# A change to a kernel

A Trainium2 kernel in raw Bass. Each change is traced through the code before it is run; then its result is given, and at the end why.

## The inputs

From the reference program:

~~~python
kernel_name = 'mk_xattn_ffn_d2_seqx_r4_a445f1'
~~~

The reference program's inputs, by name, type and shape:

~~~text
x: float32 [16, 128, 256]
ctx_1024: float32 [16, 128, 256]
mask_BxS2_if1: int32 [16, 128]
L0_xattn_igate_w: float32 [8, 768]
L0_xattn_igate_b: float32 [8]
L0_xattn_fgate_w: float32 [8, 768]
L0_xattn_fgate_b: float32 [8]
L0_xattn_ln_scale: float32 [256]
L0_ffn_w_gate: int32 [768, 256]
L0_ffn_w_up: int32 [768, 256]
L0_ffn_w_down: int32 [256, 768]
L1_xattn_W: float32 [256, 256]
L1_xattn_diagonal: float32 [256]
L1_ffn_w1_w: float32 [1024, 256]
L1_ffn_w1_s: float32 [1024]
L1_ffn_w2_w: float32 [1024, 256]
L1_ffn_w2_s: float32 [1024]
L1_ffn_h1_w: float32 [1024, 1024]
L1_ffn_h1_s: float32 [1024]
L1_ffn_h2_w: float32 [1024, 1024]
L1_ffn_h2_s: float32 [1024]
L1_ffn_w3_w: float32 [256, 1024]
L1_ffn_w3_s: float32 [256]
~~~

## The kernel

This version passes the check below. Parts that the changes do not touch are left out, as marked.

~~~python
from contextlib import ExitStack
import concourse.bass as bass
from concourse import mybir
from concourse.alu_op_type import AluOpType as ALU
ACT = mybir.ActivationFunctionType
F32 = mybir.dt.float32
F32R = mybir.dt.float32r
BF16 = mybir.dt.bfloat16
I32 = mybir.dt.int32
U16 = mybir.dt.uint16
AX = mybir.AxisListType
P = 128
NB, S, D = 16, 128, 256
NH, DH = 8, 32
KD = D // P
Q = 4
# ... lines 17 to 23 left out
UN = 2 * Q
RA = 3 + 3 * Q
ZP = 2
RZ = ZP + ZP * Q
MOVES = 16 * 2 * ZP
# ... lines 29 to 35 left out
A2 = 6
# ... lines 37 to 48 left out
class Chain:
# ... lines 50 to 56 left out
    def settle_apart(self):
        self.settle()
        self.eng.sem_inc(self.sem, 1)
        self.n += 1
    def start_apart(self):
        self.eng.sem_inc(self.sem, 1)
# ... lines 63 to 65 left out
def two_layers(nc, x_in, ctx_in, ctxT_in, mask_in, gw_in, gb_in, lns_in, l0gu_in, l0d_in, xaw_in, diag_in,
# ... lines 67 to 79 left out
    with es:
# ... lines 81 to 177 left out
        NR = NH * Q
        gi = place(g3, "gi", [NR, S], F32)
        gf = place(g3, "gf", [NR, S], F32)
        gb = place(g3, "gb", [NR, 2], F32)
        fab = place(g3, "fab", [NR, S], F32)
        fmn = place(g3, "fmn", [NR, S], F32)
        fl = place(g3, "fl", [NR, S], F32)
        one_r = place(g3, "one_r", [NR, S], F32)
        cs = place(g3, "cs", [NR, S], F32)
        Z = place(g3, "Z", [NR, 2, S], F32)
        zp = place(g3, "zp", [NR, ZP, 2, S], F32R)
        Er = place(g3, "Er", [NR, S], F32)
        assert g3[0] <= spill_at
        b3 = [r2b[0]]
        hB = place(b3, "hB", [P, 2, MB, GT], F32R)
        silB = place(b3, "silB", [P, 2, GT], F32)
        hfB = place(b3, "hfB", [P, 2, GT], F32)
        assert a3[0] <= b3[0]
        ET = place(b3, "ET", [P, 2, NR], F32)
        assert b3[0] <= nc.sbuf_usable_end, b3[0]
        ps = es.enter_context(nc.psum_tensor("ps", [P, 8, GT], F32))
        TR, EX, QK, PV = 0, 2, 4, 6
        GB, UB, OB = 2, 4, 6
        PJ, SCB, ATB = 2, 4, 5
        names = """x_first x_second x_rest ident_ld gw_ld consts mask_ld mask_free hi_ld
            raw_here raw_seen hnm_ready hve_ready lns_ready gw_lo gw_cast const_set mv_ready rstd_ready xn_ready tr_done xhi_done xlo_done x_free
            khi_done klo_done gate_done gate_copied gate_moved ab_ready ln_ready ncs_ready er_ready z_ready
            z_moved er_turned et_ready expo_done d_ready qk_done c_ready pv_done pv_used hstat_ready hrs_ready
# ... lines 206 to 212 stand in the diff
        ring_ld = [sem(f"ring_ld{i}") for i in range(RING)]
        ctxT_ld = [sem(f"ctxT_ld{i}") for i in range(2)]
        v_ld = [sem(f"v_ld{i}") for i in range(2)]
        Cts = (Ct, CtB)
        def out_slot(q):
            return ps[:, (OB, OB + 1, UB, UB + 1)[q], 0:D]
        def tr_bank(c):
            return ps[:, TR + c, :]
        def part_made(eng, part):
            if part == 0:
                eng.wait_ge(s["dve_a2"], A2)
            else:
                eng.wait_ge(s["z_ready"], 1)
        def row_of(u, part):
# ... lines 227 to 236 stand in the diff
            sp.dma_start(x[:, 0:Q, :], x_in[0:Q].rearrange("b s d -> s b d")).then_inc(s["x_first"], 16)
            sp.dma_start(graw[:, :, :], gw_in).then_inc(s["gw_ld"], 16)
            sp.dma_start(kstA[:, :, :], ctxT_in[:, :, 0:GT]).then_inc(ctxT_ld[0], 16)
            sp.dma_start(idf[:, :], ident_in).then_inc(s["ident_ld"], 16)
            sp.dma_start(gb[:, :], gb_in).then_inc(s["consts"], 16)
            sp.dma_start(tri_b[:, :], tri_in[:, 0, :]).then_inc(s["tri_ld"], 16)
            sp.dma_start(x[:, Q:2 * Q, :], x_in[Q:2 * Q].rearrange("b s d -> s b d")).then_inc(s["x_second"], 16)
            sp.dma_start(lns[:, :], lns_in.partition_broadcast(P)).then_inc(s["consts"], 16)
            sp.dma_start(s3[:, :], s3_in.partition_broadcast(P)).then_inc(s["consts"], 16)
            sp.dma_start(scol[:, :, :], s_cols_in).then_inc(s["consts"], 16)
            sp.dma_start(diag[:, :], diag_in).then_inc(s["consts"], 16)
            sp.wait_ge(s["klo_done"], 1)
            sp.dma_start(kstA[:, :, :], ctxT_in[:, :, GT:2 * GT]).then_inc(ctxT_ld[1], 16)
            def values(g, u):
                sp.dma_start(V[:, u, :, 0:D], ctx_in[bass.ds(Q * g, Q)].rearrange("b t d -> t b d"))\
                    .then_inc(v_ld[u], 16)
            def queries_in(g, u, q):
                if q == 0:
                    sp.wait_ge(s["xlo_done"], KD * (g + 1))
                    sp.wait_ge(s["xhi_done"], KD * (g + 1))
                sp.wait_ge(s["qk_done"], UN * g + 2 * q + 2)
                for j in range(Q):
                    sp.dma_start(Qb[DH * j:DH * j + DH, q % 2, :, :, j, :].bitcast(F32),
                                 xT[DH * j:DH * j + DH, u, :, :, q * S:(q + 1) * S].bitcast(F32))\
                        .then_inc(qb_ld[q % 2], 16)
            def gates_in(g):
                sp.wait_ge(s["gate_copied"], g + 1)
                sp.dma_start(gi[:, :], gsb[0:NH, :].rearrange("h (q t) -> h q t", q=Q)).then_inc(s["gate_moved"], 16)
# ... lines 265 to 273 stand in the diff
            sp.wait_ge(s["qb0_set"], 1)
            values(0, 0)
            sp.wait_ge(s["gate_copied"], 1)
            sp.dma_start(gi[:, :], gsb[0:NH, :].rearrange("h (q t) -> h q t", q=Q)).then_inc(s["gate_moved"], 16)
            queries_in(0, 0, 0)
            for g in range(2, G):
                sp.dma_start(x[:, Q * g:Q * g + Q, :], x_in[Q * g:Q * g + Q].rearrange("b s d -> s b d"))\
                    .then_inc(s["x_rest"], 16)
            sp.wait_ge(s["rows_set0"], 2)
            for part in range(ZP):
                part_made(sp, part)
                sp.dma_start(row_of(0, part), zp[:, part, 0, :].bitcast(F32)).then_inc(s["z_moved"], 16)
            queries_in(0, 0, 1)
            with sp.Fori(0, 2) as i:
                for u in range(2):
                    g = 2 * i + u
                    gn = g + 1 if u == 0 else G // 2
                    with sp.If(i < 1):
                        sp.wait_ge(s["klo_done"], 2 + u)
                        sp.dma_start(kstA[:, :, :], ctxT_in[:, :, (2 + u) * GT:(3 + u) * GT])\
                            .then_inc(ctxT_ld[u], 16)
                    queries_in(g, u, 2)
                    def early():
                        gates_in(gn)
                        sp.wait_ge(s["pv_done"], Q * g + 2)
                        values(gn, 1 - u)
                    if u == 0:
                        early()
# ... lines 302 to 310 left out
            sp.wait_ge(s["expo_done"], UN * G)
# ... lines 312 to 336 left out
            def stores(g):
                for q in range(Q):
                    sp.wait_ge(s["xD_done"], Q + Q * g + q + 1)
                    sp.dma_start(out[Q * g + q], x[:, Q * g + q, :]).then_inc(s["out_done"], 16)
            with sp.If(fl_reg > 0):
                sp.wait_ge(s["w_ld"], 48)
# ... lines 343 to 366 left out
            sp.wait_ge(s["out_done"], 16 * NB)
        @block.gpsimd
        def _(pool):
            own = [0]
            def step(ins):
                ins.then_inc(s["pool_own"], 1)
                own[0] += 1
            def settle():
                pool.wait_ge(s["pool_own"], own[0])
            nc.gpsimd.memset(sel[:, :], 0.0).then_inc(s["sel_zero"], 1)
            step(nc.gpsimd.memset(mhalf[:, :], -0.5))
            step(nc.gpsimd.memset(gw[:, :, :, :].bitcast(F32), 0.0))
            nc.gpsimd.memset(Qb[:, 0, :, :, :, :].bitcast(F32), 0.0).then_inc(s["qb0_set"], 1)
            nc.gpsimd.memset(V[:, :, :, D:], 1.0).then_inc(s["const_set"], 1)
            def inv_root(n):
                pool.wait_ge(s["mv_ready"], n + 1)
                nc.gpsimd.tensor_tensor(rstd[:, :], ve[:, :], mhalf[:, :], ALU.pow).then_inc(s["rstd_ready"], 1)
            nc.gpsimd.memset(Lr[:, :, :, :, :].bitcast(F32), -1.0).then_inc(s["lr_set"], 1)
            step(nc.gpsimd.memset(epsD[:, :], 1e-5 * D))
            settle()
            inv_root(0)
# ... lines 388 to 402 left out
            inv_root(1)
            pool.wait_ge(s["z_moved"], MOVES)
# ... lines 405 to 410 left out
                    pool.dma_start(rawx[:, bass.ds(i, 1), :], xaw_in[:, bass.ds(i, 1), :]).then_inc(s["hi_ld"], 16)
                else:
                    m = bass.ds(i * (MB // 2), MB // 2)
                    pool.dma_start(l0d[:, m, :], l0d_in[:, m, :]).then_inc(s["hi_ld"], 16)
                    pool.dma_start(rawd[:, bass.ds(i, 1), :, :].rearrange("p a m w -> p (a m) w"), l0d_in[:, m, :])\
                        .then_inc(s["hi_ld"], 16)
            pieces(0, 0)
            def lows(i):
                nc.gpsimd.tensor_tensor(xaw[:, 1, bass.ds(i, 1), :], rawx[:, bass.ds(i, 1), :],
                                        xaw[:, 0, bass.ds(i, 1), :], ALU.subtract).then_inc(s["l0_lo"], 1)
            def h_root(b, par):
                pool.wait_ge(s["hstat_ready"], b + 1)
                nc.gpsimd.tensor_tensor(hve[:, par:par + 1], hss[:, par:par + 1], epsD[:, 0:1], ALU.add)\
                    .then_inc(s["hve_ready"], 1)
                pool.wait_ge(s["hve_ready"], b + 1)
                nc.gpsimd.tensor_tensor(hrs[:, par:par + 1], hve[:, par:par + 1], mhalf[:, 0:1], ALU.pow)\
                    .then_inc(s["hrs_ready"], 1)
            with pool.Fori(0, 2) as i:
                for u in range(2):
                    g = 2 * i + u
                    gn = g + 1 if u == 0 else G // 2
                    pool.wait_ge(s["hi_ld"], 64 * (g + 1))
                    pool.sem_inc(s["raw_here"], 1)
                    if u == 0:
                        with pool.If(i > 0):
                            k_lo(G - 1, kstA[:, :, :], 1)
                            h_root(2 * Q - 1, 1)
                    else:
# ... lines 439 to 451 stand in the diff
                    h_root(Q * g + 2, 0)
            h_root(NB - 1, 1)
            inv_root(G + 2)
            pool.wait_ge(s["xA_done"], NB)
            for k in range(MD):
                pool.dma_start(h1[:, k, :], w_all_in[:, SEC_H1 + k * HD:SEC_H1 + (k + 1) * HD])\
                    .then_inc(s["h1_ld"], 16)
            for g in range(G):
                if 1 <= g < 3:
                    pool.wait_ge(s["down_done"], Q * g + 1)
                    k_lo(G + g - 1, kstC[:, g - 1, :, :], g - 1)
                if g:
                    inv_root(g + G + 2)
            pool.wait_ge(s["flag_sums"], 2)
            pool.wait_ge(s["down_done"], Q * G)
            pool.dma_start(w1[:, :, :], w_all_in[:, SEC_W1:SEC_W2].rearrange("p (k f) -> p k f", k=KD))\
                .then_inc(s["w_ld"], 16)
            pool.dma_start(w2[:, :, :], w_all_in[:, SEC_W2:SEC_W3].rearrange("p (k f) -> p k f", k=KD))\
                .then_inc(s["w_ld"], 16)
            pool.dma_start(w3[:, :, :], w_all_in[:, SEC_W3:SEC_H1].rearrange("p (k f) -> p k f", k=MD))\
                .then_inc(s["w_ld"], 16)
            with pool.Fori(0, 2) as i:
                for u in range(2):
                    g = 2 * i + u
                    with pool.If(i < 1):
                        k_lo(G + 2 + u, kstC[:, u, :, :], u)
                    for c in range(MD // G):
                        k = g * (MD // G) + c
                        pool.dma_start(h2[:, bass.ds(k, 1), :], w_all_in[:, bass.ds(k * HD + SEC_H2, HD)])\
                            .then_inc(s["h2_ld"], 16)
                    if u == 0:
                        inv_root(2 * G + g + 2)
                    else:
                        with pool.If(i < 1):
                            inv_root(2 * G + 3)
            with pool.Fori(0, 2) as i:
                for u in range(2):
                    g = 2 * i + u
                    gn = g + 1 if u == 0 else G // 2
                    if u == 0:
                        inv_root(3 * G + gn)
                    else:
                        with pool.If(i < 1):
                            inv_root(3 * G + gn)
        @block.tensor
        def _(pe):
            mm = nc.tensor.matmul
            tri_all = tri[:, :].rearrange("p (j t) -> p j t", j=1).to_broadcast([P, Q, S])
            pe.sem_inc(s["qk_done"], 4)
            pe.sem_inc(s["pv_done"], 2)
            pe.sem_inc(s["av_done"], 2 * Q)
            pe.sem_inc(s["d_out"], 1)
# ... lines 504 to 534 left out
            def turn_e(g, bank=TR + 1):
                pe.wait_ge(s["er_ready"], g + 1)
                pe.sem_inc(s["pe_own"], 1)
# ... lines 538 to 540 left out
            def expo(g, u, k):
                q, quad = k // 2, k % 2
                n = UN * g + k
                if k == 0:
# ... lines 545 to 547 left out
                    pe.wait_ge(s["z_moved"], MOVES * (g + 1))
# ... lines 549 to 554 left out
            def qk(g, u, k):
                q, quad = k // 2, k % 2
                n = UN * g + k
# ... lines 558 to 585 left out
            pe.wait_ge(s["qb0_set"], 1)
# ... lines 587 to 590 left out
            pe.wait_ge(s["idr_ready"], 1)
# ... lines 592 to 595 left out
            pe.wait_ge(s["tri_set"], 1)
            pe.wait_ge(s["lr_set"], 1)
# ... lines 598 to 600 left out
            with pe.Fori(0, 2) as i:
                for u in range(2):
                    g = 2 * i + u
                    gn = g + 1 if u == 0 else G // 2
                    more = (lambda f: f()) if u == 0 else (lambda f: if_more(pe, i, f))
                    for q in range(Q):
                        if q == Q - 1:
                            more(lambda: turn_e(gn))
                            if u == 1:
                                if_later(pe, i, flag_total)
# ... lines 611 to 614 left out
                        if q == 0:
# ... lines 616 to 620 left out
                            more(lambda: gates(gn, 1 - u))
                            pe.wait_ge(s["d_ready"], UN * g + 3)
                        else:
                            if q == 1:
                                pe.wait_ge(s["et_ready"], g + 1)
                            pv(Q * g + q - 1, u, i + 1, q - 1, UN * g + 2 * q + 2 if q < Q - 1 else None)
# ... lines 627 to 632 left out
                    else:
                        more(ahead)
            def last_pv():
                pv(NB - 1, 1, 2, Q - 1)
                pe.wait_ge(s["d_ready"], UN * G + 2)
# ... lines 638 to 652 left out
            def stage_b(general):
# ... lines 654 to 660 left out
                def two(i):
                    for u in range(2):
# ... lines 663 to 665 left out
                        for m in range(MB):
                            n = MB * g + m
                            for a, (bank, used) in enumerate(((GB, "silu_ready"), (UB, "hf_ready"))):
# ... lines 669 to 671 left out
                                if not general and n == 0:
                                    pe.wait_ge(s[("d_ready", "c_ready")[a]], UN * G + 1)
# ... lines 674 to 715 left out
            def stage_c(loop):
# ... lines 717 to 724 left out
                def two(i):
                    for u in range(2):
                        g = 2 * i + u
                        gn = g + 1 if u == 0 else G // 2
                        more = (lambda f: f()) if u == 0 else (lambda f: only_first(loop, i, f))
# ... lines 730 to 732 left out
                        if loop or g < G - 1:
                            more(lambda: keys(gn, 1 - u))
# ... lines 735 to 737 left out
                            more(lambda: queries(gn, 1 - u))
# ... lines 739 to 769 left out
            def last_group_filled():
                pe.wait_ge(s["w_ld"], 48)
# ... lines 772 to 779 left out
            def weights_here():
                pe.wait_ge(s["w_ld"], 48)
                pe.wait_ge(s["h1_ld"], 16 * MD)
                pe.wait_ge(s["h2_ld"], 16 * MD)
# ... lines 784 to 876 left out
                flag_d = stage_c(False)
                with pe.If(flag_d < 1):
                    last_group_filled()
                    stage_d(False, True)
                with pe.Else():
                    turn_al(G - 1)
                    weighted(G - 1, 1, 4)
                    stage_d(True)
            with pe.Else():
                last_pv()
                stage_b(True)
                flag_d = stage_c(True)
                with pe.If(flag_d < 1):
                    stage_d(False)
                with pe.Else():
                    stage_d(True)
        @block.scalar
        def _(act):
            fn = nc.scalar.activation
            act.sem_inc(s["flag_used"], FLAG_BUFS)
            act.sem_inc(s["d_ready"], 2)
            act.sem_inc(s["silu_ready"], 2)
            act.sem_inc(s["d_act"], 2)
            def x_hi(n, par):
                for c in range(KD):
                    act.wait_ge(s["tr_done"], n + 1)
                    fn(xT[:, par, 0, c, :], tr_bank(c), ACT.Copy).then_inc(s["xhi_done"], 1)
            def k_hi(nth, kst, par):
# ... lines 905 to 910 stand in the diff
                    .then_inc(s["hnm_ready"], 1)
                act.wait_ge(s["hnm_ready"], b + 1)
                fn(spill[:, :], flat, ACT.Square, bias=hnm[:, par:par + 1], accum_out=hss[:, par:par + 1])\
                    .then_inc(s["hstat_ready"], 1)
            def gate_copy(g, bank=TR):
                act.wait_ge(s["gate_done"], g + 1)
                fn(gsb[:, :], ps[0:2 * NH, bank, :], ACT.Copy).then_inc(s["gate_copied"], 1)
            def log_part(g):
                act.wait_ge(s["ab_ready"], g + 1)
                fn(fl[:, :], fab[:, :], ACT.Exp, scale=-1.0).then_inc(s["act_own"], 1)
                act.wait_ge(s["act_own"], g + 1)
                fn(fl[:, :], fl[:, :], ACT.Ln, bias=1.0).then_inc(s["ln_ready"], 1)
            def floor_part(g):
                act.wait_ge(s["ncs_ready"], g + 1)
                fn(Er[:, :], Er[:, :], ACT.Exp).then_inc(s["er_ready"], 1)
            def low_sum(view, to, name, over=None):
                low = view.bitcast(U16).rearrange("p (w a) -> p w a", a=2)[:, :, 0:1]
                fn((view if over is None else over).rearrange("p (w a) -> p w a", a=1), low, ACT.Copy, accum_out=to).then_inc(s[name], 1)
            def table_set(n):
                nc.scalar.add_instruction(mybir.InstLoadActFuncSet(name=nc.get_next_instruction_name(),
                                                                   engine=mybir.EngineType.Activation,
                                                                   act_func_set_id=n))
            def flag_sum():
                act.wait_ge(s["raw_seen"], G + G // 2)
                fn(facc[:, 0:2 * G], facc[:, 0:2 * G], ACT.Copy, accum_out=fsum[:, 0:1]).then_inc(s["flag_sums"], 1)
            def rows_fill(u, js):
                fn(Rr[:, u, js, :, :, :].rearrange("p j a q t -> p j (a q t)"),
                   sel[:, js].rearrange("p (j o) -> p j o", o=1).to_broadcast([P, js.stop - js.start, 2 * Q * S]),
                   ACT.Copy).then_inc(s[f"rows_set{u}"], 1)
            act.wait_ge(s["sel_zero"], 1)
            for part in range(ZP):
                r = ZP + part * Q
                act.dma_start(sel[r:r + Q, :], ident_in[0:Q, 0:Q]).then_inc(s["sel_ld"], 16)
            table_set(EXP_AND_LN)
            act.wait_ge(s["sel_ld"], 16 * ZP)
# ... lines 946 to 952 left out
            act.dma_start(gf[:, :], gsb[NH:2 * NH, :].rearrange("h (q t) -> h q t", q=Q)).then_inc(s["gate_moved"], 16)
# ... lines 954 to 957 left out
            floor_part(0)
            act.wait_ge(s["lr_set"], 1)
            for part in range(ZP):
                part_made(act, part)
                act.dma_start(columns_of(0, part), zp[:, part, 1, :].bitcast(F32)).then_inc(s["z_moved"], 16)
            with act.Fori(0, 2) as i:
                for u in range(2):
                    g = 2 * i + u
                    gn = g + 1 if u == 0 else G // 2
                    more = (lambda f: f()) if u == 0 else (lambda f: if_more(act, i, f))
                    for k in range(UN):
                        n = UN * g + k
                        quad = k % 2
                        act.wait_ge(s["expo_done"], n + 1)
                        act.wait_ge(s["c_ready"], n + 1)
                        fn(Dt[:, quad, :, :], ps[:, EX + quad, :].rearrange("p (j t) -> p j t", j=Q), ACT.Exp,
                           scale=-1.0).then_inc(s["d_ready"], 1)
                        if k == 0:
                            if u == 0:
                                with act.If(i > 0):
                                    k_hi(2, kstA[:, :, :], 1)
                            else:
                                more(lambda: k_hi(2, kstA[:, :, :], 0))
                        if k == 1:
                            more(lambda: gate_copy(gn))
                        if k == 3:
                            if u == 0:
                                with act.If(i > 0):
# ... lines 986 to 1005 stand in the diff
                            if u == 0:
                                x_hi(g + 2, u)
                                head_stats(Q * g + 2, 0)
                            else:
                                more(lambda: x_hi(3, u))
                                more(lambda: head_stats(Q + 2, 0))
            table_set(SILU)
            seen = [0]
            def look():
                n, m = seen[0], seen[0] % FLAG_BUFS
                act.wait_ge(flag_ld[m], 16 * (n // FLAG_BUFS + 1))
                low_sum(looked[m][:, :], facc[:, 2 * G + n:2 * G + n + 1], "flag_used")
                seen[0] += 1
            for g in range(G):
                for m in range(MB + 1):
                    n = MB * g + m
                    if m < MB:
                        act.wait_ge(s["gu_done"], n + 1)
                        act.wait_ge(s["hf_ready"], n + 1)
                        fn(silB[:, m % 2, :], ps[:, GB + m % 2, :], ACT.Silu, scale=SCALE_B)\
                            .then_inc(s["silu_ready"], 1)
                    if m:
                        act.wait_ge(s["hf_ready"], n + 2)
                        fn(hB[:, 0, m - 1, :], hfB[:, (m - 1) % 2, :], ACT.Copy).then_inc(s["hhi_ready"], 1)
                    if g and m in (1, 3):
                        look()
                x_hi(G + g + 1, (g + 1) % 2)
                if g == 0:
                    head_stats(NB - 2, 0)
                    act.wait_ge(s["hstat_ready"], NB - 1)
# ... lines 1036 to 1049 left out
            with act.Fori(0, 2) as i:
                for u in range(2):
                    g = 2 * i + u
                    gn = g + 1 if u == 0 else G // 2
                    more = (lambda f: f()) if u == 0 else (lambda f: if_more(act, i, f))
# ... lines 1055 to 1060 left out
                    more(lambda: relu_keys(gn))
# ... lines 1062 to 1092 left out
        def _(dve):
            v = nc.vector
            dve.sem_inc(s["c_ready"], 2)
            dve.sem_inc(s["pv_used"], 1)
            dve.sem_inc(s["hf_ready"], 2)
            dve.sem_inc(s["hlo_ready"], 2)
            dve.sem_inc(s["xB_done"], Q)
            dve.sem_inc(s["xC_done"], 2)
            dve.sem_inc(s["xD_done"], Q)
            dve.sem_inc(s["mask_free"], 1)
            dve.sem_inc(s["qrc_done"], KD)
            dve.sem_inc(s["sm_ready"], Q)
            dve.sem_inc(s["at_ready"], 1)
            dve.sem_inc(s["d_h32"], 2)
            dve.sem_inc(s["d_lo"], 2)
            def x_stats(n, b0):
                ch = Chain(dve, s["dve_prep"], 2 * Q + 1, n)
                for q in range(Q):
                    ch.step(v.bn_stats(st6[:, q, :], x[:, b0 + q, :]))
                ch.settle_apart()
                for q in range(Q):
                    ch.step(v.bn_aggr(mv[:, q, :], st6[:, q, :]))
                ch.settle()
                ch.end()
                v.tensor_scalar(ve[:, :], mv[:, :, 1], 1e-5, None, ALU.add).then_inc(s["mv_ready"], 1)
            def x_norm(n, b0):
                dve.wait_ge(s["rstd_ready"], n + 1)
                for q in range(Q):
                    last = v.tensor_scalar(xn[:, q, :], x[:, b0 + q, :], mv[:, q, 0:1], rstd[:, q:q + 1],
                                           ALU.subtract, ALU.mult)
                last.then_inc(s["xn_ready"], 1)
# ... lines 1124 to 1132 left out
            def gate_a(g):
                dve.wait_ge(s["gate_moved"], 32 * (g + 1))
                ch = Chain(dve, s["dve_a2"], A2, g)
                ch.step(v.tensor_scalar(fmn[:, :], gf[:, :], gb[:, 1:2], None, ALU.add))
                ch.settle()
                v.scalar_tensor_tensor(out=fab[:, :], in0=fmn[:, :], scalar=-1.0, in1=fmn[:, :], op0=ALU.mult,
                                       op1=ALU.max).then_inc(s["ab_ready"], 1)
                return ch
            def gate_b(g, ch):
                dve.wait_ge(s["ln_ready"], g + 1)
                ch.settle()
                ch.step(v.scalar_tensor_tensor(out=fl[:, :], in0=fmn[:, :], scalar=0.0, in1=fl[:, :],
                                               op0=ALU.min, op1=ALU.subtract))
                ch.settle()
                ch.step(v.tensor_tensor_scan(cs[:, :], one_r[:, :], fl[:, :], 0.0, ALU.mult, ALU.add))
                ch.settle()
                ch.step(v.scalar_tensor_tensor(out=Z[:, 1, :], in0=cs[:, :], scalar=gb[:, 0:1], in1=gi[:, :],
                                               op0=ALU.subtract, op1=ALU.subtract))
                ch.settle()
                ch.step(v.tensor_tensor_scan(Z[:, 0, :], Z[:, 1, :], Z[:, 1, :], BIG, ALU.min, ALU.min))
                ch.settle()
                v.tensor_tensor(Er[:, :], Z[:, 0, :], cs[:, :], ALU.subtract).then_inc(s["ncs_ready"], 1)
            def gate_c(g, ch):
                ch.step(v.tensor_copy(zp[:, 0, :, :], Z[:, :, :]))
                ch.settle()
                v.tensor_tensor(zp[:, 1, :, :], Z[:, :, :], zp[:, 0, :, :], ALU.subtract).then_inc(s["z_ready"], 1)
                ch.end()
            def floor_copy(g, par, bank=TR + 1):
                dve.wait_ge(s["er_turned"], g + 1)
                v.tensor_scalar(ET[:, par, :], ps[:, bank, 0:NR], EPS, None, ALU.add).then_inc(s["et_ready"], 1)
            def weigh(g, k):
                n, q, quad = UN * g + k, k // 2, k % 2
                dve.wait_ge(s["d_ready"], n + 3)
                dve.wait_ge(s["qk_done"], n + 5)
                dve.wait_ge(s["pv_done"], Q * g + q + 1)
                v.scalar_tensor_tensor(out=Cts[q % 2][:, quad, :, :].rearrange("p j t -> p (j t)"),
                                       in0=ps[:, QK + quad, :], scalar=RS_DH,
                                       in1=Dt[:, quad, :, :].rearrange("p j t -> p (j t)"),
                                       op0=ALU.mult, op1=ALU.mult).then_inc(s["c_ready"], 1)
            def centre(b, par):
                h = hm[:, par, :, :].rearrange("p h d -> p (h d)")
                dve.wait_ge(s["lns_ready"], 1)
                dve.wait_ge(s["hrs_ready"], b + 1)
                v.scalar_tensor_tensor(out=h, in0=h, scalar=hnm[:, par:par + 1], in1=lns[:, :],
                                       op0=ALU.add, op1=ALU.mult).then_inc(s["centred"], 1)
            def add_on(b, par):
                dve.wait_ge(s["centred"], b + 1)
                v.scalar_tensor_tensor(out=x[:, b, :], in0=hm[:, par, :, :].rearrange("p h d -> p (h d)"),
                                       scalar=hrs[:, par:par + 1], in1=x[:, b, :],
                                       op0=ALU.mult, op1=ALU.add).then_inc(s["xA_done"], 1)
            def head_norm(b, q):
# ... lines 1184 to 1191 stand in the diff
                dve.wait_ge(s["pv_done"], b + 3)
# ... lines 1193 to 1200 stand in the diff
                ch.step(v.reciprocal(den[:, 2, :, :], den[:, 1, :, :]))
                ch.settle()
                v.tensor_tensor(hm[:, q % 2, :, :].rearrange("p (a j) d -> p a j d", a=2), pvb[:, :, :, 0:DH],
# ... lines 1204 to 1209 stand in the diff
            v.memset(one_r[:, :], 1.0)
            v.memset(onec[:, :], 1.0)
            v.memset(facc[:, :], 0.0)
            v.memset(Qb[:, 1, :, :, :, :].bitcast(F32), 0.0).then_inc(s["const_set"], 1)
            dve.wait_ge(s["x_first"], 16)
            x_stats(0, 0)
            x_norm(0, 0)
            dve.wait_ge(s["ident_ld"], 16)
            v.tensor_copy(idr[:, :], idf[:, :]).then_inc(s["idr_ready"], 1)
            dve.wait_ge(s["tri_ld"], 16)
            v.tensor_copy(tri[:, :], tri_b[:, :]).then_inc(s["tri_set"], 1)
            k_lo(0, 0)
            x_lo(0, 0)
            dve.wait_ge(s["x_second"], 16)
            x_stats(1, Q)
            x_norm(1, Q)
            dve.wait_ge(s["consts"], CONSTS)
            v.tensor_scalar(diag[:, :], diag[:, :], -1.0, None, ALU.mult).then_inc(s["ndiag"], 1)
            ch = gate_a(0)
            gate_b(0, ch)
            gate_c(0, ch)
            v.tensor_scalar(lns[:, :], lns[:, :], float(D) ** 0.5, None, ALU.mult).then_inc(s["lns_ready"], 1)
            x_lo(1, 1)
            k_lo(1, 1)
            floor_copy(0, 0, PV + 1)
            with dve.Fori(0, 2) as i:
                for u in range(2):
                    g = 2 * i + u
                    gn = g + 1 if u == 0 else G // 2
                    more = (lambda f: f()) if u == 0 else (lambda f: if_more(dve, i, f))
                    last = 2 * Q - 1 if u == 0 else Q * g - 1
                    before = (lambda f: if_later(dve, i, f)) if u == 0 else (lambda f: f())
                    state = {}
                    for q in range(Q):
                        b = Q * g + q
# ... lines 1245 to 1250 stand in the diff
                                finish(last, 1 - u, Q - 1, norm=True)
                            before(close)
                            if u == 0:
                                dve.wait_ge(s["pv_used"], Q * g + 1)
                                dve.wait_ge(s["x_rest"], 16 * (G - 2))
                                x_stats(g + 2, 8 - 8 * i)
                            else:
# ... lines 1258 to 1279 stand in the diff
                    dve.wait_ge(s["xA_done"], NB)
                if g == G - 1:
                    dve.wait_ge(s["xB_done"], 2 * Q)
                if g:
                    x_stats(G + g + 1, b1)
                for m in range(MB + 1):
                    n = MB * g + m
                    if g and m == 1:
                        x_norm(G + g + 1, b1)
                    if m < MB:
                        dve.wait_ge(s["hlo_ready"], n + 1)
                        dve.wait_ge(s["silu_ready"], n + 3)
                        v.scalar_tensor_tensor(out=hfB[:, m % 2, :], in0=ps[:, UB + m % 2, :], scalar=SCALE_B,
                                               in1=silB[:, m % 2, :], op0=ALU.mult, op1=ALU.mult)\
                            .then_inc(s["hf_ready"], 1)
                    if n == 0:
                        finish(NB - 1, 1, Q - 1)
                    if m:
                        dve.wait_ge(s["hhi_ready"], n)
                        v.tensor_tensor(hB[:, 1, m - 1, :], hfB[:, (m - 1) % 2, :], hB[:, 0, m - 1, :],
                                        ALU.subtract).then_inc(s["hlo_ready"], 1)
                for q in range(Q):
                    if q == 2:
                        x_lo(G + g + 1, 1 - u)
                        if g == G - 1:
                            dve.wait_ge(s["xB_done"], 3 * Q)
                            x_stats(2 * G + 1, Q)
                    b = Q * g + q
# ... lines 1308 to 1310 left out
                    if g == 0 and q >= 2:
                        head_norm(NB + q - Q, q)
                if g == G - 1:
                    x_norm(2 * G + 1, Q)
            dve.wait_ge(s["xB_done"], NB + Q)
            dve.wait_ge(s["ndiag"], 1)
# ... lines 1317 to 1319 left out
            def add_values(g):
                dve.wait_ge(s["rrs_ready"], g + 1)
# ... lines 1322 to 1338 left out
            with dve.Fori(0, 2) as i:
                for u in range(2):
                    g = 2 * i + u
                    gn = g + 1 if u == 0 else G // 2
                    more = (lambda f: f()) if u == 0 else (lambda f: if_more(dve, i, f))
                    if u == 1:
                        if_more(dve, i, flag_two)
                        if_later(dve, i, lambda: x_lo(3 * G, 0))
                    dve.wait_ge(s["sc_done"], g + 1)
                    dve.wait_ge(s["mask_free"], g + 2)
                    dve.sem_inc(s["dve_d"], 1)
# ... lines 1350 to 1352 left out
                    more(lambda: x_lo(2 * G + g + 1, 1 - u))
# ... lines 1354 to 1356 left out
                    else:
                        more(lambda: x_stats(2 * G + 3, 3 * Q))
                    dve.wait_ge(s["at_done"], g + 1)
                    v.tensor_copy(alT[:, :, :].rearrange("p q t -> p (q t)"), ps[:, ATB, :]).then_inc(s["at_ready"], 1)
                    if u == 0:
                        x_norm(2 * G + g + 2, 8 - 8 * i)
                    else:
                        more(lambda: x_norm(2 * G + 3, 3 * Q))
                    more(lambda: scale_queries(gn))
                    more(lambda: mask(gn))
                    v.reciprocal(rrs[:, :], rsm[:, :]).then_inc(s["rrs_ready"], 1)
                    more(lambda: add_values(g))
            for i in range(2):
                for u in range(2):
# ... lines 1371 to 1387 left out
                    for idx in range(MD, 3 * MD):
# ... lines 1389 to 1394 left out
                        if L == 2 and m == 2:
                            nxt = lambda: x_norm(3 * G + gn, Q * gn)
# ... lines 1397 to 1403 left out
                        v.tensor_copy(dst[:, 0, m, :], h32[:, m % 2, :]).then_inc(s["dh_own"], 1)
                        dve.wait_ge(s["dh_own"], 2 * MD * g + idx - MD + 1)
                        v.tensor_tensor(dst[:, 1, m, :], h32[:, m % 2, :], dst[:, 0, m, :], ALU.subtract)\
                            .then_inc(s["d_lo"], 1)
                    for q in range(Q):
# ... lines 1409 to 1411 left out
                        v.tensor_tensor(ot[:, q % 2, :], out_slot(q), s3[:, :], ALU.mult)\
                            .then_inc(s["ot_ready"], 1)
                        dve.wait_ge(s["ot_ready"], b + 1)
                        v.tensor_tensor(x[:, b, :], x[:, b, :], ot[:, q % 2, :], ALU.add).then_inc(s["xD_done"], 1)
def if_later(eng, i, f):
    with eng.If(i > 0):
        f()
# ... lines 1419 to 1421 left out
def kernel(x, ctx_1024, mask_BxS2_if1, L0_xattn_igate_w, L0_xattn_igate_b, L0_xattn_fgate_w, L0_xattn_fgate_b,
# ... lines 1423 to 1436 left out
    gate_b = np.stack([np.repeat(np.asarray(b)[order], Q) for b in (L0_xattn_igate_b, L0_xattn_fgate_b)], 1)
# ... lines 1438 to 1451 left out
    arrays = {
# ... lines 1453 to 1457 left out
        "gb_in": gate_b,
# ... lines 1459 to 1478 left out
~~~

## The check

Each version is built for the chip and then run in the instruction-level simulator with its race detector on. The run must end, and the outputs must be finite and agree with the reference within bounds. A version can fail by a data race, a semaphore race, a deadlock, NaN or inf, wrong values, a read of memory that it has not written, or a refusal by the build. The simulator fills memory that was never written with NaN and refuses most reads of bytes that still belong to an earlier tile.

## Change 1, to the kernel above

~~~diff
--- before.py
+++ after.py
@@ -206,7 +206,7 @@
             flag_used flag_sums flag_tot flag_ready l0_lo gu_done silu_ready hf_ready hhi_ready hlo_ready
             down_done xA_done xB_done kr_done qr_done krc_done qrc_done sc_done sm_ready al_ready at_done at_ready
             av_done xC_done d_pre d_sil d_h32 d_hi d_lo d_act d_out xD_done
-            qb0_set ndiag rrs_ready idr_ready sel_zero sel_ld tri_ld tri_set lr_set rows_set0 rows_set1 dh_own ot_ready dve_prep dve_a2 dve_unit dve_b centred dve_d pool_own act_own out_done pe_own w_ld h1_ld h2_ld""".split()
+            qb0_set ndiag rrs_ready idr_ready sel_zero sel_ld tri_ld tri_set lr_set rows_set0 rows_set1 pieces_go dh_own ot_ready dve_prep dve_a2 dve_unit dve_b centred dve_d pool_own act_own out_done pe_own w_ld h1_ld h2_ld""".split()
         s = {n: sem(n) for n in names}
         qb_ld = [sem(f"qb_ld{i}") for i in range(2)]
         flag_ld = [sem(f"flag_ld{i}") for i in range(FLAG_BUFS)]
@@ -227,10 +227,6 @@
             return Rr[part:part + 1, u, :, :, :, :].bitcast(F32)
         def columns_of(u, part):
             return Lr[ZP + part * Q:ZP + part * Q + Q, u, :, :, :].bitcast(F32)
-        def move_rows(sp, u):
-            for part in range(ZP):
-                sp.dma_start(row_of(u, part), zp[:, part, 0, :].bitcast(F32)).then_inc(s["z_moved"], 16)
-                sp.dma_start(columns_of(u, part), zp[:, part, 1, :].bitcast(F32)).then_inc(s["z_moved"], 16)
         block = es.enter_context(nc.Block())
         @block.sync
         def _(sp):
@@ -265,9 +261,14 @@
                 sp.dma_start(gf[:, :], gsb[NH:2 * NH, :].rearrange("h (q t) -> h q t", q=Q))\
                     .then_inc(s["gate_moved"], 16)
             def lead_in(g, u):
-                sp.wait_ge(s["z_ready"], g + 1)
                 sp.wait_ge(s["rows_set1"], 2)
-                move_rows(sp, u)
+                for part in range(ZP):
+                    if part == 0:
+                        sp.wait_ge(s["dve_a2"], A2 * (g + 1))
+                    else:
+                        sp.wait_ge(s["z_ready"], g + 1)
+                    sp.dma_start(row_of(u, part), zp[:, part, 0, :].bitcast(F32)).then_inc(s["z_moved"], 16)
+                    sp.dma_start(columns_of(u, part), zp[:, part, 1, :].bitcast(F32)).then_inc(s["z_moved"], 16)
                 queries_in(g, u, 0)
                 queries_in(g, u, 1)
             sp.wait_ge(s["const_set"], 2)
@@ -439,13 +440,17 @@
                         with pool.If(i < 1):
                             k_lo(2, kstA[:, :, :], 0)
                         h_root(Q * g - 1, 1)
-                    h_root(Q * g, 0)
-                    inv_root(g + 2)
                     if u == 0:
+                        pool.wait_ge(s["gate_moved"], 32 * (g + 2))
+                        pool.sem_inc(s["pieces_go"], 1)
                         pieces(i, 1)
                     else:
                         with pool.If(i < 1):
+                            pool.wait_ge(s["gate_moved"], 32 * (g + 2))
+                            pool.sem_inc(s["pieces_go"], 1)
                             pieces(1, 0)
+                    h_root(Q * g, 0)
+                    inv_root(g + 2)
                     if u == 0:
                         lows(i)
                     h_root(Q * g + 1, 1)
@@ -905,6 +910,7 @@
                 act.wait_ge(ctxT_ld[par], 16 * nth)
                 fn(kT[:, par, 0, :, :], kst, ACT.Copy).then_inc(s["khi_done"], 1)
             def head_stats(b, par):
+                act.wait_ge(s["hstat_ready"], b)
                 act.wait_ge(s["pv_used"], b + 2)
                 flat = hm[:, par, :, :].rearrange("p h d -> p (h d)")
                 fn(spill[:, :], flat, ACT.Copy, scale=-1.0 / D, accum_out=hnm[:, par:par + 1])\
@@ -986,20 +992,27 @@
                                     head_stats(2 * Q - 1, 1)
                             else:
                                 head_stats(Q * g - 1, 1)
+                        if k == 4:
                             more(lambda: log_part(gn))
-                        if k == 4:
                             head_stats(Q * g, 0)
                         if k == 5:
                             more(lambda: floor_part(gn))
                         if k == UN - 1:
                             head_stats(Q * g + 1, 1)
-                        if k == (UN - 1, 2)[u]:
+                        def raw_sums():
                             act.wait_ge(s["raw_here"], g + 1)
                             low_sum(rawgu[:, bass.ds(i, 1), u, :].rearrange("p a w -> p (a w)"),
                                     facc[:, bass.ds(2 * g, 1)], "raw_seen", unused[:, 0:HB])
                             if u == 1:
                                 low_sum(rawd[:, bass.ds(i, 1), :, :].rearrange("p a m w -> p (a m w)"),
                                         facc[:, bass.ds(2 * g + 1, 1)], "raw_seen", unused[:, HB:2 * HB])
+                        if k == 2 and u == 1:
+                            if_later(act, i, raw_sums)
+                        if k == UN - 1:
+                            if u == 0:
+                                raw_sums()
+                            else:
+                                more(raw_sums)
                         if k == UN // 2 and u == 1:
                             if_later(act, i, flag_sum)
                         if k == UN - 1:
@@ -1184,8 +1197,6 @@
                 centre(b, q % 2)
                 add_on(b, q % 2)
             def finish(b, par, q, norm=False):
-                if norm:
-                    centre(b - 1, (q - 1) % 2)
                 ch = Chain(dve, s["dve_unit"], 4, b)
                 pvb = ps[:, PV:PV + 2, 0:Q * PVW].rearrange("p a (j w) -> p a j w", j=Q)
                 floor = ET[:, par, :].rearrange("p (j a q) -> p a j q", a=2, q=Q)[:, :, :, q]
@@ -1193,8 +1204,6 @@
                 ch.step(v.tensor_scalar(den[:, 0, :, :], pvb[:, :, :, PVW // 2], -1.0, EPS, ALU.mult, ALU.add))
                 ch.step(v.scalar_tensor_tensor(out=den[:, 1, :, :], in0=pvb[:, :, :, PVW // 2], scalar=EPS, in1=floor,
                                                op0=ALU.add, op1=ALU.max))
-                if norm:
-                    add_on(b - 1, (q - 1) % 2)
                 ch.settle()
                 ch.step(v.tensor_tensor(den[:, 1, :, :], den[:, 0, :, :], den[:, 1, :, :], ALU.max))
                 ch.settle()
@@ -1204,6 +1213,8 @@
                                 den[:, 2, :, :].rearrange("p a (j o) -> p a j o", o=1).to_broadcast([P, 2, Q, DH]),
                                 ALU.mult).then_inc(s["pv_used"], 1)
                 ch.end()
+                if norm:
+                    head_norm(b - 1, q - 1)
             def flag_one():
                 dve.wait_ge(s["flag_tot"], 1)
                 v.tensor_scalar(fint[:, 0:1], ps[0:1, TR, 0:1], 0.0, None, ALU.is_gt).then_inc(s["flag_ready"], 1)
@@ -1245,6 +1256,9 @@
                         if q == Q - 1 and u == 1:
                             if_later(dve, i, flag_one)
                         weigh(g, 2 * q)
+                        if q == 2:
+                            more(lambda: gate_b(gn, state["ch"]))
+                            more(lambda: gate_c(gn, state["ch"]))
                         weigh(g, 2 * q + 1)
                         if q == 0:
                             def close():
@@ -1258,22 +1272,24 @@
                                 if_later(dve, i, lambda: dve.wait_ge(s["xA_done"], 2 * Q))
                                 x_stats(g + 2, 12 - 8 * i)
                         if q == 1:
+                            finish(b - 1, u, q - 1)
                             more(lambda: state.update(ch=gate_a(gn)))
-                            finish(b - 1, u, q - 1, norm=(u == 1))
-                            more(lambda: gate_b(gn, state["ch"]))
-                            more(lambda: gate_c(gn, state["ch"]))
-                            if u == 0:
+                            if u == 1:
+                                head_norm(b - 2, Q - 1)
+                            else:
                                 before(lambda: head_norm(last, Q - 1))
                         if q == 2:
-                            finish(b - 1, u, q - 1, norm=True)
+                            finish(b - 1, u, q - 1)
+                            x_norm(g + 2, (8, 12)[u] - 8 * i)
                             more(lambda: floor_copy(gn, 1 - u))
-                            x_norm(g + 2, (8, 12)[u] - 8 * i)
+                            head_norm(b - 2, q - 2)
                         if q == Q - 1:
-                            finish(b - 1, u, q - 1, norm=True)
+                            finish(b - 1, u, q - 1)
                             if u == 0:
                                 x_lo(g + 2, u)
                             else:
                                 more(lambda: x_lo(3, u))
+                            head_norm(b - 2, q - 2)
             for g in range(G):
                 u, b1 = g % 2, Q * ((g + 1) % G)
                 if g == 2:
~~~

### Trace

1. Inventory, in diff order.
 - Names: `pieces_go` is added.
 - `move_rows` is removed. `lead_in` now issues the same four DMAs inline; part 0 is gated by `dve_a2`, part 1 by `z_ready`.
 - Pool: a wait on `gate_moved` and an increment of `pieces_go` precede `pieces`, which moves ahead of `h_root(Q*g, 0)` and `inv_root(g + 2)`.
 - `head_stats`: a wait `hstat_ready >= b` is added.
 - Scalar: `log_part(gn)` moves from k=3 to k=4. The raw sums of u=1 run at k=7 for i=0 and at k=2 for i=1.
 - `finish`: the interleaved `centre`/`add_on` become a trailing `head_norm(b - 1, q - 1)`.
 - Vector loop: `gate_b`/`gate_c` move between `weigh(g, 4)` and `weigh(g, 5)`; norms follow `finish`; `x_norm` precedes `floor_copy`.

2. Does `dve_a2 >= A2 * (g + 1)` prove that `zp[:, 0]` is written? Steps per gate unit: `fmn` 1, `fl` 2, `cs` 3, `Z[:, 1]` 4, `Z[:, 0]` 5, `zp[:, 0]` 6. A2 is 6, so the values are 12, 18 and 24 for g = 1, 2, 3. The sixth increment is attached to the `tensor_copy` itself, and `ch.step` uses this semaphore only in the gate unit. Both DMAs of part 0 read bytes already written. Part 1 is covered by `z_ready` g+1. The concurrent Vector read of `zp[:, 0]` is read against read. Each group still adds 4 × 16 = 64 = MOVES.

3. Could the earlier DMAs overwrite `Rr`/`Lr` slot u still in use? `gate_c(gn)` follows `weigh(g, 4)`, which waits on `d_ready` of group g. That comes after `expo_done` of group g, and the Trainium skill's TensorE page states that MATMULs complete in program order, so group g-1's use of the slot is over. For rewriting `zp`, `expo(g, u, 0)` waits `z_moved >= MOVES * (g + 1)`, which precedes the same `weigh`. Both are ordered.

4. Can the Pool wait `gate_moved >= 32 * (g + 2)` stall for ever? Values: 64 at g=0, 96 at g=1, 128 at g=2; g=3 is skipped. Supply is 32 per group, 128 in all. Group gn's gate DMAs need `gate_copy(gn)` at k=1 and the gate matmul, which uses x of g+1, normalised one group earlier. Nothing there needs `inv_root(g + 2)` or `h_root(Q * g)`. At g=1, the sync queue's `klo_done >= 3` comes from Pool's `k_lo(2, ...)`, issued before the new wait. The u=1 call of the sync gate load is left out, but no gate-load line changes. `pieces_go` has no printed waiter. No cycle appears.

5. Do earlier `pieces` overwrite rows that `raw_sums` still reads? Destination `rawgu` is indexed by i and u in the printed uses, `rawx` and `rawd` by i, and `raw_sums` waits `raw_here >= g + 1`. Part of `pieces` is left out. `raw_seen` ends at 1+2+1+2 = 6 = G + G//2; the last two come at k=2 of g=3, before `flag_sum` at k=4. Moving i=0's sums to k=7 only delays reads of slots not reloaded.

6. Gate chain by hand at g=0. Scalar does Exp k=4, then `log_part(1)`, which waits `ab_ready >= 2`. Vector reaches `gate_a(1)` after `weigh(0, 3)` and `finish(0)`, then `weigh(0, 4)` and `gate_b`, whose `ln_ready` comes from that `log_part`. Next `ncs_ready` feeds `floor_part` at k=5; Exp k=5 is issued before it, so `weigh(0, 5)` is not starved. `head_stats(0)` at k=4 waits `pv_used >= 2`, already given by `finish(0)`. At g=1, `head_norm(3)` waits `hrs_ready >= 4`: Scalar's k=3 statistics, then Pool's `h_root(3, 1)` ahead of the new Pool wait. No circle. The position of `qk(g, u, 4)` on TensorE is left out.

7. Head norm order at g=1: q=0 `finish(3)`, norm 2; q=1 `finish(4)`, norm 3; q=2 `finish(5)`, norm 4; q=3 `finish(6)`, norm 5; next, `finish(7)`, norm 6. Slot `hm[0]` is normed for 2 before `finish(4)` writes it; `hm[1]` for 3 before `finish(5)`. At the end, norm 13 runs in g=3, `finish(15)` in the next stage, then the kept lines norm 14 and 15. All 16 appear once.

8. Are `hnm` and `hrs` reused too soon? `head_stats(b + 2)` waits `pv_used >= b + 4`; with one preset, that is `finish(b + 2)`, issued after `add_on(b)`. Pool's write of `hrs` follows that statistic. The new `hstat_ready >= b` is satisfied in sequence: 3, 4, 5, 6 in group 1.

9. `x_norm(g + 2)` now precedes `floor_copy(gn)`. Formerly `xn_ready` implied that bank TR+1 had been read; now it does not. Could TensorE transpose x into `tr_bank(1)` while Vector still reads E there? The PSUM page calls a write and a read of one bank and quadrant at once a collision. The printed TensorE wait on `et_ready` is at q=1 of the next group. The transpose's waits and place, after `turn_e(gn)`, are left out: if it stands behind a wait on `c_ready` of `weigh(g, 6)`, that follows `floor_copy`; if only `xn_ready` guards it, the accesses race. Printed lines do not show the race.

10. `gi`/`gf` are reloaded for gn+1 only after `gate_copied` of the next group, whose Scalar turn follows `floor_part`, hence `ncs_ready` and all reads by `gate_b`. Deferring `gate_b` leaves that chain whole.

11. Forecast: no certain fault is found. The riskiest new overlap is bank TR+1 in step 9, a data race if its guard is missing. The riskiest new read, of `zp[:, 0]`, is closed by `sp.wait_ge(s["dve_a2"], A2 * (g + 1))`. A pass is expected, with a data race next in likelihood.

Verdict before the run: it passes the check (chance of passing: 62 in 100).

### Result

The version passed the check. It also gave the right result on a Trainium2 chip.

## Why change 1 passed

A near version failed with a data race:

~~~text
RaceCondition: Single-core race (core 0)
WRITE(spill_105) without proper synchronization with prior op WRITE(spill_105) which is Activation instruction #35, but this WRITE is only synchronized with Activation instructions through #34.
Prior Instruction I-9121 : ACT Activation wait:S[hnm_ready]>=R[Activation_tmp_9091] out=[dt.float32@spill_105_set:[[256, 128], [1, 256]], dt.float32@hss_79_set+1:[[2, 128], [1, 1]]] in=[dt.float32@hm_93_set+256:[[512, 128], [1, 256]], dt.float32@hnm_78_set+1:[[2, 128], [1, 1]], 1, 0] func=ActivationFunctionType.Square  update:S[hstat_ready]++1
[cut]
~~~

From that version to this one:

~~~diff
--- before.py
+++ after.py
@@ -207,5 +207,5 @@
             down_done xA_done xB_done kr_done qr_done krc_done qrc_done sc_done sm_ready al_ready at_done at_ready
             av_done xC_done d_pre d_sil d_h32 d_hi d_lo d_act d_out xD_done
-            qb0_set ndiag rrs_ready idr_ready sel_zero sel_ld tri_ld tri_set lr_set rows_set0 rows_set1 dh_own ot_ready dve_prep dve_a2 dve_unit dve_b centred dve_d pool_own act_own out_done pe_own w_ld h1_ld h2_ld""".split()
+            qb0_set ndiag rrs_ready idr_ready sel_zero sel_ld tri_ld tri_set lr_set rows_set0 rows_set1 pieces_go dh_own ot_ready dve_prep dve_a2 dve_unit dve_b centred dve_d pool_own act_own out_done pe_own w_ld h1_ld h2_ld""".split()
         s = {n: sem(n) for n in names}
         qb_ld = [sem(f"qb_ld{i}") for i in range(2)]
@@ -443,8 +443,10 @@
                     if u == 0:
                         pool.wait_ge(s["gate_moved"], 32 * (g + 2))
+                        pool.sem_inc(s["pieces_go"], 1)
                         pieces(i, 1)
                     else:
                         with pool.If(i < 1):
                             pool.wait_ge(s["gate_moved"], 32 * (g + 2))
+                            pool.sem_inc(s["pieces_go"], 1)
                             pieces(1, 0)
                     h_root(Q * g, 0)
@@ -909,4 +911,5 @@
                 fn(kT[:, par, 0, :, :], kst, ACT.Copy).then_inc(s["khi_done"], 1)
             def head_stats(b, par):
+                act.wait_ge(s["hstat_ready"], b)
                 act.wait_ge(s["pv_used"], b + 2)
                 flat = hm[:, par, :, :].rearrange("p h d -> p (h d)")
~~~

The near version breaks at the scratch `spill`: both activations of every `head_stats` write it. The message names the earlier write, a `Square` with accumulator `hss_79_set+1`, so an odd block, and says a later write is synchronized only through #34, not #35. The later instruction is unnamed; likely it is the first `Copy` of the next `head_stats`, for example block 2 after block 1.

Before the change, `finish(b, ..., norm=True)` ran `centre(b - 1, ...)` first, which waits `hrs_ready >= b`. Pool's `h_root(b - 1, ...)` raises that after `hstat_ready >= b`. So `pv_used >= b + 2`, given by `finish(b)`, also proved the previous `Square` complete. The change puts the norm after `pv_used`, and that proof is gone.

`act.wait_ge(s["hstat_ready"], b)` restores it directly: `hstat_ready` reaches b when the `Square` of block b - 1 completes. The near version lacks this line. It also lacks the `pieces_go` increments, which no printed line waits on and which do not touch `spill`.

The deciding rule follows from the message, taking the later write to be that `Copy`: the checker demands a completed-write proof even between two Activation instructions. The Trainium skill's PSUM page calls the ScalarE queue strict FIFO; the checker does not accept issue order as synchronization here. No printed line reads `spill`, so harm from the near version on a chip is doubtful; no chip run of it is shown.

The trace in hindsight. The forecast was right, but the trace never examined `spill`. Step 8 came nearest: it tested `hnm` and `hrs` and noted that `hstat_ready >= b` is met at 3, 4, 5, 6 in group 1, without asking which pair that wait orders or what moving `centre` behind `pv_used` had removed.



Step 4 (the sync gate load), step 5 (`pieces`), step 6 (`qk`) and step 9 (the transposes) rest partly on left-out lines. Step 9's doubt over bank TR+1 is settled for the checker, which reported no race; separately, the chip run gave the right result. The deadlock doubts of steps 4 and 6 are settled by the run ending.

To carry over. When a change moves work behind a semaphore increment, list what that increment used to prove through the moved work's waits, including ordering of scratch outputs such as `spill` written repeatedly by one engine.
